# A change to a kernel

A Trainium2 kernel in raw Bass. Each change is traced through the code before it is run; then its result is given, and at the end why.

## The inputs

From the reference program:

~~~python
kernel_name = 'mk_xattn_ffn_d1_seqx_r2_7e6635'
~~~

The reference program's inputs, by name, type and shape:

~~~text
x: float32 [8, 512, 512]
ctx_1024: float32 [8, 77, 512]
mask_BxS_ff1: float32 [8, 512]
mask_BxS2_ik0: int32 [8, 77]
L0_xattn_Ws: float32 [512, 512]
L0_xattn_W: float32 [512, 512]
L0_xattn_w: float32 [512, 1]
L0_xattn_b: float32 [1, 512]
L0_xattn_Wcw: float32 [1, 512]
L0_xattn_bcw: float32 [1]
L0_xattn_Wcb: float32 [1, 512]
L0_xattn_bcb: float32 [1]
L0_ffn_gate_w: float32 [8, 512]
L0_ffn_gate_b: float32 [8]
L0_ffn_w1: float32 [8, 512, 2048]
L0_ffn_b1: float32 [8, 2048]
L0_ffn_w2: float32 [8, 2048, 512]
L0_ffn_b2: float32 [8, 512]
~~~

## The kernel

This version passes the check below. Parts that the changes do not touch are left out, as marked.

~~~python
import concourse.bass as bass
from concourse import mybir
from contextlib import ExitStack
def xattn_moe_kernel(nc, x, ctx, mask, Ws, W, w, b, Wcw, bcw, Wcb, bcb, gate_w, gate_b, w1, b1, w2, b2, out):
    fp32 = mybir.dt.float32
    i32 = mybir.dt.int32
    u32 = mybir.dt.uint32
    f32r = mybir.dt.float32r
    ALU = mybir.AluOpType
    ACT = mybir.ActivationFunctionType
    X = mybir.AxisListType.X
    ds = bass.ds
    P = 128
    B, S, D = x.shape
    T = ctx.shape[1]
    E, _, FF = w1.shape
    DC = D // P
    NI = S // P
    NF = FF // P
    TOK = B * S
# ... lines 21 to 23 left out
    G = 4
# ... lines 25 to 31 left out
    PAY = D + 4
    QF = 2
    NU = NF // QF
    NW = 4
    assert NU % 2 == 0 and NS == NW + 1 and NU >= 4
    buf = nc.dram_tensor("dispatched", (E * CAP, PAY), fp32, kind="Internal").ap()
    out_rows = out.rearrange("b s d -> (b s) d")
    st = ExitStack()
    with st:
        def sb(name, shape, dt=fp32):
            return st.enter_context(nc.sbuf_tensor(name, shape, dt))
        def sem(name):
            return st.enter_context(nc.semaphore(name))
        def phase():
            return st.enter_context(ExitStack())
        def part(stack, name, shape, dt=fp32):
            return stack.enter_context(nc.sbuf_tensor(name, shape, dt))[(slice(None),) * len(shape)]
        b1T = sb("b1T", [P, E * NF])
        tiles_ctl = sb("tiles_ctl", [1, E], i32)
        slot_idx = [sb(f"slot_idx{k}", [P, NI], u32) for k in (0, 1)]
        ident = sb("ident", [P, P])
        triu = sb("triu", [P, P])
        ones = sb("ones", [P, P])
        onesel = sb("onesel", [P, G, G])
        wsel = sb("wsel", [P, G, G])
        w_col = sb("w_col", [P, DC])
# ... lines 58 to 64 stand in the diff
        active = sb("active", [T, B])
        kpos = sb("kpos", [T, 4, B])
        t_index = sb("t_index", [P, 1])
        col_index = sb("col_index", [P, P])
        group_edge = sb("group_edge", [1, B, NG])
        past_edge = sb("past_edge", [1, B, NG])
        counts = sb("counts", [1, 4, B])
        ctl = sb("ctl", [1, 2, B], i32)
        erev = sb("erev", [P, E])
# ... lines 74 to 103 left out
        load_n = sb("load_n", [1, 3, E])
        tile_edge = sb("tile_edge", [1, E, NS - 1])
        past_tile = sb("past_tile", [1, E, NS - 1])
        attention = phase()
        prelude = phase()
        Ws_sb = part(prelude, "Ws_sb", [P, DC, D])
        ctx_sb = part(prelude, "ctx_sb", [T, B, D])
        perm = part(prelude, "perm", [T, B, T])
        wc_wide = part(prelude, "wc_wide", [P, 2, DC, P])
        ctxT = part(prelude, "ctxT", [P, DC, B, T])
# ... lines 114 to 119 stand in the diff
        rho_rows = part(attention, "rho_rows", [G, S])
        z = part(attention, "z", [P, NI, T])
        zs = part(attention, "zs", [P, NI, T])
# ... lines 123 to 137 stand in the diff
        w1s = [part(experts, f"w1s{k}", [P, DC, QF * P]) for k in (0, 1)]
        w2s = [part(experts, f"w2s{k}", [P, QF, D]) for k in (0, 1)]
        xin = part(experts, "xin", [P, 2, NS, PAY])
        hx = [part(experts, f"hx{k}", [P, D]) for k in (0, 1)]
        y_out = part(experts, "y_out", [P, NS, D])
        b2wide = part(experts, "b2wide", [P, 2, D])
        relu_out = part(experts, "relu_out", [P, QF, CAP])
        xh = part(experts, "xh", [P, 2, DC, CAP], f32r)
        xl = part(experts, "xl", [P, 2, DC, CAP], f32r)
        w1h = [part(experts, f"w1h{k}", [P, DC, QF * P], f32r) for k in (0, 1)]
        w1l = [part(experts, f"w1l{k}", [P, DC, QF * P], f32r) for k in (0, 1)]
        w2h = [part(experts, f"w2h{k}", [P, QF, D], f32r) for k in (0, 1)]
        w2l = [part(experts, f"w2l{k}", [P, QF, D], f32r) for k in (0, 1)]
        hh = [part(experts, f"hh{k}", [P, QF, CAP], f32r) for k in (0, 1)]
        hl = [part(experts, f"hl{k}", [P, QF, CAP], f32r) for k in (0, 1)]
        PS = st.enter_context(nc.psum_tensor("PS", [P, 8, 512], fp32))
        bankA = [PS[:, q, :] for q in (0, 1, 6, 7)]
        bankP = [PS[:, 2, :], PS[:, 3, :]]
        bankR = PS[0:G, 2:4, :]
        bankT = PS[:, 4, :]
        bankL = PS[:, 5, :]
        bankY = PS[:, 0:NS, :]
        bankH = [PS[:, 5, :], PS[:, 6, :]]
        bankH4 = PS[:, 7, :]
# ... lines 162 to 165 left out
        s_ldw = sem("small_weights_loaded")
        s_ldW = sem("W_loaded")
        s_x = [sem(f"x_loaded_{n}") for n in range(B)]
        s_blank = sem("slots_blanked")
        s_pre = sem("prelude_dve_step")
        s_preA = sem("prelude_bank_filled")
        s_preF = sem("prelude_bank_read")
        s_preA2 = sem("attended_keys_counted")
        s_perm = sem("permutations_built")
        s_gw = sem("gate_weights_transposed")
        s_gwr = sem("gate_weights_in_sbuf")
        s_wide = sem("wide_columns_built")
# ... lines 178 to 183 stand in the diff
        s_sum = sem("partial_ready")
        s_gch = sem("partial_chain")
        s_hfree = sem("rho_key_done")
        s_rfree = sem("bankR_read")
        s_row = sem("rho_group_transposed")
        s_ep = sem("epilogue_chain")
        s_zs = sem("scores_shifted")
        s_exp = sem("exp_done")
        s_wsin = sem("gates_in_ready")
# ... lines 193 to 198 left out
        s_gsum = sem("exp_sums_ready")
        s_oh = sem("onehot_ready")
        s_cnt = sem("expert_counts_ready")
        s_slot = sem("slots_ready")
        s_store = [sem(f"x2_stored_{k}") for k in (0, 1)]
        s_scat = sem("rows_dispatched")
        s_payfree = sem("payload_dispatched")
# ... lines 206 to 215 left out
        s_tiles = sem("slot_tiles_counted")
# ... lines 217 to 229 left out
        rawL = bankL[:, 0:NI * E].rearrange("p (i e) -> p i e", i=NI)
        cntL = bankL[:, NI * E:3 * NI * E].rearrange("p (q i e) -> p q i e", q=2, i=NI)
# ... lines 232 to 235 left out
        FILLS = [s for p in range(NU // 2 - 1) for s in (p, p + 2)]
        assert sorted(set(FILLS)) == list(range(NS))
        PRE_FILLS = B + 2 + 4 + 2 * DC + 1
        EPI_STEPS = 42
        def wait_apart(engine, semaphore, value):
            value = value if isinstance(value, int) else engine.to_reg(value)
            engine.wait_ge(s_const, 1)
            engine.wait_ge(semaphore, value)
        block = st.enter_context(nc.Block())
        @block.sync
        def _(sp):
# ... lines 247 to 252 left out
            sp.dma_start(W_sb[:, :, :], W.rearrange("(c p) e -> p c e", p=P)).then_inc(s_ldW, 16)
# ... lines 254 to 262 left out
            def batch(bb, k):
                sp.wait_ge(s_x2, bb + 1)
                sp.dma_start(out[bb].rearrange("(i p) d -> p i d", p=P), pay[k][:, :, 0:D]).then_inc(s_store[k], 16)
# ... lines 266 to 272 left out
            def load_rows(e):
                sp.dma_start(xin[:, ds(e % 2, 1), :, :].rearrange("p k s d -> p (k s) d"),
                             buf[ds(e * CAP, CAP), :].rearrange("(s p) d -> p s d", p=P)).then_inc(s_xin, 16)
                sp.dma_start(b2wide[:, ds(e % 2, 1), :].rearrange("p k d -> p (k d)"),
                             b2[ds(e, 1), :].broadcast_to([P, D])).then_inc(s_b2, 16)
            sp.wait_ge(s_slot, B + 1)
            sp.wait_ge(s_scat, B * NI * 16)
            sp.wait_ge(s_tiles, 1)
# ... lines 281 to 306 left out
            sp.wait_ge(s_blank, 16)
        @block.gpsimd
        def _(pool):
            pool.memset(ones[:, :], 1.0).then_inc(s_const, 1)
            pool.memset(ident[:, :], 0.0).then_inc(s_const, 1)
            pool.memset(blank[:, :], 0.0).then_inc(s_const, 1)
            pool.memset(onesel[:, :, :], 0.0).then_inc(s_const, 1)
# ... lines 314 to 326 left out
                      allow_small_or_imprecise_dtypes=True).then_inc(s_const, 1)
            pool.iota(tokid[:, :], pattern=[[P, NI]], base=0, channel_multiplier=1,
                      allow_small_or_imprecise_dtypes=True).then_inc(s_const, 1)
            pool.wait_ge(s_const, 13)
            pool.affine_select(out=ident[:, :], in_=ident[:, :], compare_op=ALU.not_equal, fill=1.0,
                               base=0, pattern=[[-1, P]], channel_multiplier=1).then_inc(s_const, 1)
            pool.affine_select(out=triu[:, :], in_=ones[:, :], compare_op=ALU.is_ge, fill=0.0,
                               base=0, pattern=[[1, P]], channel_multiplier=-1).then_inc(s_const, 1)
# ... lines 335 to 341 stand in the diff
            pool.wait_ge(s_const, 17)
            pool.wait_ge(s_ldw, 9 * 16)
            pool.wait_ge(s_x[B - 1], 16)
# ... lines 345 to 350 stand in the diff
                    pool.indirect_dma_start(buf, bass.IndirectOffsetOnAxis(ap=slot_idx[k][:, i:i + 1], axis=0),
                                            pay[k][:, i, :], None, bounds_check=E * CAP - 1,
                                            oob_is_err=False).then_inc(s_scat, 16)
                pool.wait_ge(s_scat, (bb + 1) * NI * 16)
                pool.sem_inc(s_payfree, 1)
            with pool.Fori(0, HB_) as i:
                for k in (0, 1):
                    batch(2 * i + k, k)
            for k in (0, 1):
                pool.wait_ge(s_store[k], HB_ * 16 + 16)
            with pool.Fori(0, E) as e:
# ... lines 362 to 367 left out
                pool.sem_inc(s_yfree, 1)
        @block.scalar
        def _(act):
            act.dma_start(gw_rows[:, :], gate_w).then_inc(s_ldw, 16)
            act.dma_start(b1rows[:, :], b1.rearrange("e (f p) -> (e f) p", p=P)).then_inc(s_ldw, 16)
            act.dma_start(w_col[:, :], w.rearrange("(c p) o -> p (c o)", p=P),
                          allow_slow_non_contiguous=True).then_inc(s_ldw, 16)
            act.dma_start(b_col[:, :], b.rearrange("o (c p) -> p (o c)", p=P),
                          allow_slow_non_contiguous=True).then_inc(s_ldw, 16)
            act.dma_start(wc_col[:, 0, :], Wcw.rearrange("o (c p) -> p (o c)", p=P),
                          allow_slow_non_contiguous=True).then_inc(s_ldw, 16)
            act.dma_start(wc_col[:, 1, :], Wcb.rearrange("o (c p) -> p (o c)", p=P),
                          allow_slow_non_contiguous=True).then_inc(s_ldw, 16)
# ... lines 381 to 386 stand in the diff
                f += 1
                act.wait_ge(s_preA, f)
                return bankP[(f - 1) % 2]
            for n in range(B):
                bk = filled()
                act.activation(ctxT[:, :, n, :], bk[:, 0:DC * T].rearrange("p (c t) -> p c t", c=DC),
                               ACT.Copy).then_inc(s_preF, 1)
            for hf in (0, 1):
                bk = filled()
                act.activation(z_half(bias_row, hf), bk[:, 0:HB_ * T], ACT.Copy).then_inc(s_preF, 1)
            for which in (cw_row, cb_row):
                for hf in (0, 1):
                    bk = filled()
                    act.activation(z_half(which, hf), bk[:, 0:HB_ * T], ACT.Copy).then_inc(s_preF, 1)
            act.wait_ge(s_ldw, 9 * 16)
# ... lines 402 to 408 left out
            act.activation(b1T[:, :], bk[:, 0:E * NF], ACT.Copy).then_inc(s_preF, 1)
# ... lines 410 to 415 left out
            def batch(bb, k):
                n = act.value_load(ctl[0:1, 0, ds(bb, 1)], min_val=1, max_val=NG)
                k0 = act.value_load(ctl[0:1, 1, ds(bb, 1)], min_val=0, max_val=B * NG)
                wait_apart(act, s_afree, 2 * DC * (bb + 1))
# ... lines 420 to 436 left out
            act.wait_ge(s_tiles, 1)
            def w1_high(j, k, n):
                act.wait_ge(s_w1[k], (n + 1) * 16)
                act.wait_ge(s_up, HP * j + HP)
                act.activation(w1h[k][:, :, :], w1s[k][:, :, :], ACT.Copy).then_inc(s_w1h, 1)
            def w2_high(j, k, n):
                act.wait_ge(s_w2[k], (n + 1) * 16)
                act.wait_ge(s_dn, j + 1)
                act.activation(w2h[k][:, :, :], w2s[k][:, :, :], ACT.Copy).then_inc(s_w2h, 1)
            def hidden(j):
                for m in range(HP):
                    act.wait_ge(s_hl, HP * j + m + 1)
                    wait_apart(act, s_up, HP * (j + 2) + m + 1)
                    for f in ([m] if m < QF else range(QF)):
                        src, cols = (bankH[f], slice(0, WIDE)) if m < QF else                             (bankH4[:, f * P:(f + 1) * P], slice(WIDE, CAP))
                        ins = act.activation(relu_out[:, f, cols], src, ACT.Relu, bias=b1T[:, ds(j * QF + f, 1)])
                    ins.then_inc(s_hf, 1)
            def x_high(fill, e, s, bank):
# ... lines 455 to 463 stand in the diff
                w2_high(e * NU, 0, e * (NU // 2))
            def expert(e, last):
                w1_high(e * NU + 2, 0, e * (NU // 2) + 1)
                hidden(e * NU + 1)
                w2_high(e * NU + 1, 1, e * (NU // 2))
                with act.Fori(0, NU // 2 - 2) as p:
                    j = e * NU + 2 * p + 2
                    n = e * (NU // 2) + p + 1
                    fill = (e + 1) * len(FILLS) + 2 * p
                    w1_high(j + 1, 1, n)
# ... lines 474 to 479 left out
                    w1_high(j + 2, 0, n + 1)
# ... lines 481 to 484 left out
                fill = (e + 2) * len(FILLS) - 2
                w1_high(j + 1, 1, n)
# ... lines 487 to 490 left out
                if not last:
                    x_high(fill + 1, e + 1, NU // 2, 1)
                    w1_high(j + 2, 0, n + 1)
# ... lines 494 to 502 left out
        def _(dve):
            def wait(engine, semaphore, value):
                engine.wait_ge(semaphore, value)
            class Chain:
                def __init__(self, semaphore, base):
                    self.semaphore, self.base, self.n = semaphore, base, 0
                def link(self, ins, apart=False):
                    self.n += 1
                    ins.then_inc(self.semaphore, 1)
                    (wait_apart if apart else wait)(dve, self.semaphore, self.base + self.n)
            dve.sem_inc(s_rfree, 1)
            dve.sem_inc(s_hfree, G)
            dve.sem_inc(s_yr, 1)
            dve.sem_inc(s_up, 2 * HP)
            dve.sem_inc(s_hf, HP)
            dve.sem_inc(s_hl, HP)
            dve.sem_inc(s_dn, 2)
            pre = Chain(s_pre, 0)
            dve.wait_ge(s_mask, 16)
            dve.wait_ge(s_const, 17)
            pre.link(dve.tensor_copy(maskf[:, :], mask_i[:, :]))
            dve.memset(PS[0:G, 3, :], 0.0)
            pre.link(dve.tensor_scalar(active[:, :], maskf[:, :], 0.0, None, ALU.is_gt))
            dve.wait_ge(s_preA2, 1)
            cnt_cum, cnt_all = bankT[0:T, 0:B], bankT[:, B:2 * B]
            pre.link(dve.tensor_copy(kpos[:, 3, :], cnt_cum))
            pre.link(dve.scalar_tensor_tensor(kpos[:, 0, :], bankT[0:T, B:2 * B], t_index[0:T, 0:1], kpos[:, 3, :],
                                              ALU.add, ALU.subtract))
            pre.link(dve.scalar_tensor_tensor(kpos[:, 1, :], kpos[:, 3, :], -1.0, kpos[:, 0, :],
                                              ALU.add, ALU.subtract))
            pre.link(dve.tensor_tensor(kpos[:, 2, :], kpos[:, 1, :], active[:, :], ALU.mult))
            pre.link(dve.tensor_tensor(kpos[:, 3, :], kpos[:, 2, :], kpos[:, 0, :], ALU.add))
            for n in range(B):
                dve.tensor_scalar(maskw[:, n, :], ones[0:T, :], maskf[:, n:n + 1], None, ALU.mult)
                ins = dve.tensor_scalar(perm[:, n, :], col_index[0:T, 0:T], kpos[:, 3, n:n + 1], None, ALU.is_equal)
            ins.then_inc(s_perm, 1)
            pre.link(dve.tensor_copy(counts[:, 0, :], bankT[0:1, B:2 * B]))
            pre.link(dve.tensor_tensor(past_edge[:, :, :], counts[:, 0, :][:, :, None].broadcast_to([1, B, NG]),
                                       group_edge[:, :, :], ALU.is_gt))
            pre.link(dve.tensor_reduce(counts[:, 1, :], past_edge[:, :, :], X, ALU.add))
            pre.link(dve.tensor_scalar(counts[:, 1, :], counts[:, 1, :], 1.0, None, ALU.max))
            pre.link(dve.tensor_tensor_scan(counts[:, 2, :], ones[0:1, 0:B], counts[:, 1, :], 0.0,
                                            ALU.mult, ALU.add))
            pre.link(dve.tensor_tensor(counts[:, 3, :], counts[:, 2, :], counts[:, 1, :], ALU.subtract))
            pre.link(dve.tensor_copy(ctl[:, 0, :], counts[:, 1, :]))
# ... lines 548 to 558 stand in the diff
                chain.link(dve.tensor_scalar(v, var, EPS, None, ALU.add))
                chain.link(dve.tensor_scalar(y_bits, v.bitcast(i32), -0.5, MAGIC, ALU.mult, ALU.add))
                for _ in range(3):
                    chain.link(dve.tensor_tensor(t0, y, y, ALU.mult))
                    chain.link(dve.scalar_tensor_tensor(t1, t0, -0.5, v, ALU.mult, ALU.mult))
                    chain.link(dve.scalar_tensor_tensor(y, t1, 1.5, y, ALU.add, ALU.mult))
                return y, v
            def moments(chain, batches):
                for n in batches:
                    dve.wait_ge(s_x[n], 16)
                    for i in range(NI):
                        ins = dve.bn_stats(ln_st[:, n, i, :], x_all[:, n, i, :])
                chain.link(ins)
                for n in batches:
                    for i in range(NI):
                        ins = dve.bn_aggr(ln_mv[:, n, i, :], ln_st[:, n, i, :])
                chain.link(ins)
                some = slice(batches[0], batches[-1] + 1)
                dve.tensor_copy(mean_x[:, some, :], ln_mv[:, some, :, 0])
                chain.link(dve.tensor_copy(var_x[:, some, :], ln_mv[:, some, :, 1]))
                y, v = rsqrt(chain, rstd_x[:, some, :], var_x[:, some, :], some)
                chain.link(dve.tensor_tensor(std_x[:, some, :], v, y, ALU.mult))
            def one(tensor, n):
                return tensor[:, ds(n, 1), :].rearrange("p b i -> p (b i)")
            def normalise(n):
                for i in range(NI):
                    ins = dve.tensor_scalar(xn[:, i, :], x_all[:, ds(n, 1), i, :].rearrange("p b d -> p (b d)"),
# ... lines 586 to 614 stand in the diff
            dve.tensor_copy(lraw[1][:, 0, :, :], rawL).then_inc(s_lread, 1)
            def groups(bb):
                n = dve.value_load(ctl[0:1, 0, ds(bb, 1)], min_val=1, max_val=NG)
                k0 = dve.value_load(ctl[0:1, 1, ds(bb, 1)], min_val=0, max_val=B * NG)
                with dve.Fori(0, n) as g:
                    kk = k0 + g
                    for t in range(G):
                        dve.wait_ge(s_h, kk * G + t + 1)
                        dve.wait_ge(s_hfree, kk * G + t + 3)
                        chain = Chain(s_gch, kk * 2 * G + 2 * t)
                        part = partial[:, t % 2, :]
                        chain.link(dve.tensor_scalar(part, h_ring[:, t, 1, :], w_col[:, 1:2], None, ALU.mult))
                        chain.link(dve.scalar_tensor_tensor(part, h_ring[:, t, 2, :], w_col[:, 2:3], part,
                                                            ALU.mult, ALU.add))
                        dve.scalar_tensor_tensor(part, h_ring[:, t, 3, :], w_col[:, 3:4], part,
                                                 ALU.mult, ALU.add).then_inc(s_sum, 1)
# ... lines 631 to 639 left out
            def gates_of_experts(bb, k):
                dve.wait_ge(s_lge, bb + 1)
                dve.tensor_reduce(psum_e[:, :], lge[:, :, :], X, ALU.add).then_inc(s_gsum, 1)
                wait_apart(dve, s_gsum, bb + 1)
                dve.reciprocal(pay[k][:, :, D + 2], psum_e[:, :]).then_inc(s_slot, 1)
            def epilogue(bb, ib, k, last):
                ep = Chain(s_ep, bb * EPI_STEPS)
                rT = bankT.rearrange("p (i t) -> p i t", i=NI)[:, :, G:G + T]
                def key_row(r):
                    return r[:, ds(bb, 1), :].broadcast_to([P, NI, T])
                ep.link(dve.tensor_tensor(z[:, :, :], rT, key_row(bias_row), ALU.add))
                ep.link(dve.tensor_reduce(mx[:, :], z[:, :, :], X, ALU.max))
# ... lines 652 to 659 stand in the diff
                ep.link(dve.tensor_tensor(pw[:, 1, :, :], prob[:, :, :], key_row(cb_row), ALU.mult))
                dve.reciprocal(rden[:, :], nd[:, 0, :])
                ep.link(dve.tensor_reduce(nd[:, 1:3, :], pw[:, :, :, :], X, ALU.add))
                dve.tensor_tensor(ws_in[:, :, :], nd[:, 1:3, :], rden[:, None, :].broadcast_to([P, 2, NI]),
                                  ALU.mult).then_inc(s_wsin, 1)
                gates_of_experts(bb, 1 - k)
                mean, var = one(mean_x, bb), one(var_x, bb)
                rstd, std = one(rstd_x.bitcast(fp32), bb), one(std_x, bb)
                gate, shift = ws[:, 0, :], ws[:, 1, :]
                scale, offset, tmp, sq, to_h2 = (affine[:, q, :] for q in range(5))
                dve.wait_ge(s_ws, 2 * bb + 2)
                ep.link(dve.tensor_tensor(tmp, gate, rstd, ALU.mult))
                dve.tensor_scalar(scale, tmp, 1.0, None, ALU.add)
                ep.link(dve.tensor_tensor(sq, tmp, mean, ALU.mult))
                ep.link(dve.tensor_tensor(offset, shift, sq, ALU.subtract))
                dve.wait_ge(s_payfree, bb + 1)
                dve.wait_ge(s_store[k], ib * 16 + 16)
                for i in range(NI):
                    ins = dve.tensor_scalar(pay[k][:, i, 0:D], x_all[:, ds(bb, 1), i, :].rearrange("p b d -> p (b d)"),
                                            scale[:, i:i + 1], offset[:, i:i + 1], ALU.mult, ALU.add)
                ins.then_inc(s_x2, 1)
                ep.link(dve.tensor_tensor(sq, scale, scale, ALU.mult))
                dve.tensor_tensor(pay[k][:, :, D], mean, shift, ALU.add)
                ep.link(dve.tensor_tensor(tmp, sq, var, ALU.mult))
                y, _ = rsqrt(ep, rstd_2[:, :, :], tmp[:, None, :], slice(0, 1))
                y = y.rearrange("p b i -> p (b i)")
                dve.tensor_copy(pay[k][:, :, D + 1], y)
                dve.tensor_copy(pay[k][:, :, D + 3], tokid[:, :])
                ep.link(dve.tensor_tensor(to_h2, scale, y, ALU.mult))
                ep.link(dve.tensor_tensor(to_h2, to_h2, std, ALU.mult))
                raw = lraw[k][:, 0, :, :]
                ep.link(dve.tensor_tensor(lg[:, :, :], raw, to_h2[:, :, None].broadcast_to([P, NI, E]), ALU.mult))
                ep.link(dve.tensor_tensor(lg[:, :, :], lg[:, :, :], gb_row[:, None, :].broadcast_to([P, NI, E]), ALU.add))
                ep.link(dve.tensor_reduce(top[:, 0, :], lg[:, :, :], X, ALU.max))
                top_wide = top[:, 0, :][:, :, None].broadcast_to([P, NI, E])
                dve.tensor_tensor(lgd[:, :, :], lg[:, :, :], top_wide, ALU.subtract).then_inc(s_lgd, 1)
                ep.link(dve.tensor_tensor(eq[:, :, :], lg[:, :, :], top_wide, ALU.is_equal))
                ep.link(dve.tensor_tensor(eq[:, :, :], eq[:, :, :], erev[:, None, :].broadcast_to([P, NI, E]), ALU.mult))
# ... lines 698 to 700 left out
                ep.link(dve.tensor_scalar(pos[:, 3, :], tokid[:, :], float(S), None, ALU.add))
# ... lines 702 to 710 left out
                ep.link(dve.tensor_copy(run[:, 0, :], run[:, NI, :]))
                for i in range(NI):
                    ep.link(dve.tensor_tensor(run[:, i + 1, :], run[:, i, :], tot[:, i, :], ALU.add))
                ep.link(dve.tensor_tensor(cume[:, 0, :, :], cnt, run[:, 0:NI, :], ALU.add))
                ep.link(dve.tensor_tensor(cume[:, 0, :, :], cume[:, 0, :, :], onehot[:, :, :], ALU.mult))
                ep.link(dve.tensor_tensor(cume[:, 1, :, :], onehot[:, :, :],
                                          ebase[:, None, :].broadcast_to([P, NI, E]), ALU.mult))
                ep.link(dve.tensor_reduce(pos[:, 0:2, :], cume[:, :, :, :], X, ALU.add))
                ep.link(dve.tensor_scalar(pos[:, 2, :], pos[:, 0, :], float(CAP), BIG, ALU.is_gt, ALU.mult))
# ... lines 720 to 734 stand in the diff
                groups(B - 2 + k)
                epilogue(B - 2 + k, HB_ - 1, k, True)
            gates_of_experts(B, 1)
            fin = Chain(s_fin, 0)
            fin.link(dve.tensor_copy(load_n[:, 0, :], run[0:1, NI, :]))
# ... lines 740 to 748 stand in the diff
                dve.wait_ge(s_w1h, j + 1)
                dve.tensor_tensor(w1l[k][:, :, :], w1s[k][:, :, :], w1h[k][:, :, :].bitcast(fp32), ALU.subtract)\
                   .then_inc(s_w1l, 1)
            def w2_low(j, k):
                dve.wait_ge(s_w2h, j + 1)
                dve.tensor_tensor(w2l[k][:, :, :], w2s[k][:, :, :], w2h[k][:, :, :].bitcast(fp32), ALU.subtract)\
                   .then_inc(s_w2l, 1)
            def hidden(j, k):
                for m in range(HP):
# ... lines 758 to 763 left out
                    dve.tensor_tensor(low, src, high.bitcast(fp32), ALU.subtract).then_inc(s_hl, 1)
            def x_rows(fill, e, s, b):
                dve.wait_ge(s_xin, (e + 1) * 16)
                if fill is not None:
                    dve.wait_ge(s_xf, fill - 1)
                rows = rows_of(e)
                tile = lambda a, z: rows[:, ds(s, 1), a:z].rearrange("p s d -> p (s d)")
                dve.tensor_scalar(hx[b][:, :], tile(0, D), tile(D, D + 1), tile(D + 1, D + 2),
                                  ALU.subtract, ALU.mult).then_inc(s_hx, 1)
            def x_low(fill, e, s, bank):
                dve.wait_ge(s_xh, fill + 1)
                cols = [q[:, ds(e % 2, 1), :, ds(s * P, P)].rearrange("p k c n -> p (k c) n") for q in (xh, xl)]
                dve.tensor_tensor(cols[1], bankH[bank].rearrange("p (c n) -> p c n", c=DC), cols[0].bitcast(fp32),
                                  ALU.subtract).then_inc(s_xl, 1)
            def residual(e):
# ... lines 779 to 782 left out
                for s in range(NS):
                    dve.scalar_tensor_tensor(y_out[:, s, :], b2e, rows[:, s, D + 2:D + 3], rows[:, s, 0:D],
                                             ALU.mult, ALU.add)
                dve.tensor_copy(out_idx[:, :], rows[:, :, D + 3]).then_inc(s_u, 1)
            def finish(e):
# ... lines 788 to 790 left out
                for s in range(NS):
                    dve.scalar_tensor_tensor(y_out[:, s, :], bankY[:, s, :], rows[:, s, D + 2:D + 3], y_out[:, s, :],
                                             ALU.mult, ALU.add).then_inc(s_yr, 1)
# ... lines 794 to 797 left out
            def expert(e, last):
                def pair(j, fill, p, tail):
                    w1_low(j + 1, 1)
                    if not last:
                        x_rows(fill, e + 1, p, 0)
                        x_rows(fill + 1, e + 1, p + 2, 1)
                    hidden(j, 0)
                    if not last:
                        x_low(fill, e + 1, p, 0)
                    w2_low(j, 0)
                    if not last:
                        x_low(fill + 1, e + 1, p + 2, 1)
# ... lines 810 to 812 left out
                    w2_low(j + 1, 1)
                w1_low(e * NU + 2, 0)
                hidden(e * NU + 1, 1)
                w2_low(e * NU + 1, 1)
                with dve.Fori(0, NU // 2 - 2) as p:
                    pair(e * NU + 2 * p + 2, (e + 1) * len(FILLS) + 2 * p, p, False)
                pair(e * NU + NU - 2, (e + 2) * len(FILLS) - 2, NU // 2 - 2, True)
                residual(e)
# ... lines 821 to 830 stand in the diff
            expert(E - 1, True)
        @block.tensor
        def _(pe):
            pe.wait_ge(s_const, 17)
# ... lines 835 to 845 stand in the diff
                    if not (isinstance(n, int) and n == 0):
                        wait_apart(pe, s_afree, n * 2 * DC - DC + c + 1)
                    for i in range(NI):
# ... lines 849 to 873 stand in the diff
            def bank():
                nonlocal f
                f += 1
                if f > 2:
                    pe.wait_ge(s_preF, f - 2)
                return bankP[(f - 1) % 2]
            for n in range(B):
                bk = bank()
# ... lines 882 to 893 left out
            pe.wait_ge(s_wide, 1)
            pe.wait_ge(s_preF, B)
            for m in (0, 1):
                for hf in (0, 1):
                    bk = bank()
                    for c in range(DC):
                        ins = pe.matmul(bk[:, 0:HB_ * T], wc_wide[:, m, c, :], keys(c, hf),
# ... lines 901 to 903 left out
            for c2 in range(DC):
                for hf in (0, 1):
                    bk = bank()
                    for c in range(DC):
                        ins = pe.matmul(bk[:, 0:HB_ * T], Ws_sb[:, c, c2 * P:(c2 + 1) * P], keys(c, hf),
                                        start=(c == 0), stop=(c == DC - 1))
                    ins.then_inc(s_preA, 1)
            bk = bank()
            pe.transpose(bk[:, 0:E * NF], b1rows[:, :], ident[:, :]).then_inc(s_preA, 1)
# ... lines 913 to 920 stand in the diff
                for i in range(NI):
                    ins = pe.matmul(bankT[:, ds(g * G + i * P, G)], rho_rows[:, i * P:(i + 1) * P],
                                    ident[0:G, 0:G], start=True, stop=True)
                ins.then_inc(s_row, 1)
            def batch(bb, k, last):
                n = pe.value_load(ctl[0:1, 0, ds(bb, 1)], min_val=1, max_val=NG)
                k0 = pe.value_load(ctl[0:1, 1, ds(bb, 1)], min_val=0, max_val=B * NG)
                with pe.Fori(0, n) as g:
# ... lines 929 to 931 left out
                    for t in range(G):
                        wait_apart(pe, s_h, kk * G + t + 1)
                        pe.matmul(bk, wsel[:, t, :], h_ring[:, t, 0, :], start=(t == 0), stop=False)
                        wait_apart(pe, s_sum, kk * G + t + 1)
                        pe.matmul(bk, onesel[:, t, :], partial[:, t % 2, :], start=False,
                                  stop=(t == G - 1)).then_inc(s_hfree, 1)
                        if t == 0:
                            tokens_first(kk + bb, g)
                tokens_first(k0 + n + bb, n)
# ... lines 941 to 960 stand in the diff
                with pe.Else():
                    with pe.If(n < NS):
                        emit(NW)
                    with pe.Else():
                        emit(NS)
            def fill(n, b, j=None):
                pe.wait_ge(s_hx, n + 1)
                if j is None:
# ... lines 969 to 972 left out
                for c in range(DC):
                    ins = pe.transpose(bankH[b][:, c * P:(c + 1) * P], hx[b][:, c * P:(c + 1) * P], ident[:, :])
                ins.then_inc(s_xf, 1)
            def up(e, j, k, n, fills):
# ... lines 977 to 979 left out
                def product(dst, f, a, z):
                    for c in range(DC):
                        for m, (wt, xt) in enumerate(((w1h, xh), (w1h, xl), (w1l, xh))):
                            ins = pe.matmul(dst, wt[k][:, c, f * P:(f + 1) * P],
                                            xt[:, ds(e % 2, 1), c, a:z].rearrange("p k n -> p (k n)"),
# ... lines 985 to 999 left out
            def down(j, k, n, first=False, between=None):
                pe.wait_ge(s_w2l, j + 1)
                pe.wait_ge(s_hl, HP * (j + 2))
                def emit(tiles):
                    for f in range(QF):
                        if f == QF - 1 and between is not None:
                            between()
                        for s in range(tiles):
                            for m, (ht, wt) in enumerate(((hh, w2h), (hh, w2l), (hl, w2h))):
                                ins = pe.matmul(bankY[:, s, :], ht[k][:, f, s * P:(s + 1) * P], wt[k][:, f, :],
# ... lines 1010 to 1013 left out
            def expert(e, last):
                n = pe.value_load(tiles_ctl[0:1, ds(e, 1)], min_val=1, max_val=NS)
                base = (e + 1) * len(FILLS)
# ... lines 1017 to 1028 left out
                if not last:
                    n_next = pe.value_load(tiles_ctl[0:1, ds(e + 1, 1)], min_val=1, max_val=NS)
                    up(e + 1, (e + 1) * NU, 0, n_next, base + len(FILLS))
                down(e * NU + NU - 1, 1, n)
            for m in range(len(FILLS)):
                fill(m, m % 2)
            n_first = pe.value_load(tiles_ctl[0:1, 0:1], min_val=1, max_val=NS)
            up(0, 0, 0, n_first, len(FILLS))
# ... lines 1037 to 1058 left out
~~~

## The check

Each version is built for the chip and then run in the instruction-level simulator with its race detector on. The run must end, and the outputs must be finite and agree with the reference within bounds. A version can fail by a data race, a semaphore race, a deadlock, NaN or inf, wrong values, a read of memory that it has not written, or a refusal by the build. The simulator fills memory that was never written with NaN and refuses most reads of bytes that still belong to an earlier tile.

## Change 1, to the kernel above

~~~diff
--- before.py
+++ after.py
@@ -58,7 +58,8 @@
         b_col = sb("b_col", [P, DC])
         wc_col = sb("wc_col", [P, 2, DC])
         bc_col = sb("bc_col", [P, 2])
-        gwT = sb("gwT", [P, DC, E])
+        gwT_high = sb("gwT_high", [P, DC, E], f32r)
+        gwT_low = sb("gwT_low", [P, DC, E], f32r)
         gb_row = sb("gb_row", [P, E])
         mask_i = sb("mask_i", [T, B], i32)
         maskf = sb("maskf", [T, B])
@@ -114,6 +115,8 @@
         maskw = part(prelude, "maskw", [T, B, P])
         b1rows = part(prelude, "b1rows", [E * NF, P])
         gw_rows = part(prelude, "gw_rows", [E, D])
+        W_sb = part(prelude, "W_sb", [P, DC, D])
+        blank = part(prelude, "blank", [P, PAY])
         prelude.close()
         h_ring = part(attention, "h_ring", [P, G, DC, S])
         partial = part(attention, "partial", [P, 2, S])
@@ -123,15 +126,16 @@
         prob = part(attention, "prob", [P, NI, T])
         pw = part(attention, "pw", [P, 2, NI, T])
         pay = [part(attention, f"pay{k}", [P, NI, PAY]) for k in (0, 1)]
-        W_sb = part(attention, "W_sb", [P, DC, D])
+        W_high = part(attention, "W_high", [P, DC, D], f32r)
+        W_low = part(attention, "W_low", [P, DC, D], f32r)
         xn = part(attention, "xn", [P, NI, D])
-        xnT = part(attention, "xnT", [P, DC, S])
+        xnT_high = part(attention, "xnT_high", [P, DC, S], f32r)
+        xnT_low = part(attention, "xnT_low", [P, DC, S], f32r)
         featT = [part(attention, f"featT{k}", [P, DC, S]) for k in (0, 1)]
         txtT = part(attention, "txtT", [P, DC, B, TP])
         bias_row = part(attention, "bias_row", [P, B, T])
         cw_row = part(attention, "cw_row", [P, B, T])
         cb_row = part(attention, "cb_row", [P, B, T])
-        blank = part(attention, "blank", [P, PAY])
         x_all = part(attention, "x_all", [P, B, NI, D])
         attention.close()
         experts = phase()
@@ -178,6 +182,9 @@
         s_ctl = sem("group_counts_ready")
         s_ln = sem("ln_chain")
         s_xn = sem("xn_ready")
+        s_xnhigh = sem("xnT_high_parts_ready")
+        s_Wsplit = sem("W_split")
+        s_clear = sem("psum_cleared")
         s_afull = sem("bankA_filled")
         s_afree = sem("bankA_read")
         s_h = sem("tanh_ready")
@@ -335,7 +342,6 @@
             pool.affine_select(out=onesel[:, :, :], in_=onesel[:, :, :], compare_op=ALU.not_equal, fill=1.0,
                                base=0, pattern=[[1, G], [-1, G]], channel_multiplier=0).then_inc(s_const, 1)
             pool.memset(blank[:, PAY - 1:PAY], BIG).then_inc(s_const, 1)
-            pool.sem_inc(s_payfree, 2)
             for k in (0, 1):
                 pool.sem_inc(s_store[k], 16)
             pool.sem_inc(s_yfree, 1)
@@ -345,6 +351,7 @@
             pool.dma_start(buf.rearrange("(s p) d -> p s d", p=P),
                            blank[:, None, :].broadcast_to([P, E * NS, PAY])).then_inc(s_blank, 16)
             pool.wait_ge(s_blank, 16)
+            pool.sem_inc(s_payfree, 2)
             def batch(bb, k):
                 wait_apart(pool, s_slot, bb + 2)
                 for i in range(NI):
@@ -381,6 +388,8 @@
             act.dma_start(bc_col[:, 0:1], bcw.rearrange("(a o) -> a o", a=1).broadcast_to([P, 1])).then_inc(s_ldw, 16)
             act.dma_start(bc_col[:, 1:2], bcb.rearrange("(a o) -> a o", a=1).broadcast_to([P, 1])).then_inc(s_ldw, 16)
             act.dma_start(gb_row[:, :], gate_b.rearrange("(a o) -> a o", a=1).broadcast_to([P, E])).then_inc(s_ldw, 16)
+            act.wait_ge(s_ldW, 16)
+            act.activation(W_high[:, :, :], W_sb[:, :, :], ACT.Copy).then_inc(s_Wsplit, 1)
             f = 0
             def filled():
                 nonlocal f
@@ -455,9 +464,9 @@
                 act.wait_ge(s_xf, fill + 1)
                 act.activation(xh[:, ds(e % 2, 1), :, ds(s * P, P)].rearrange("p k c n -> p (k c) n"),
                                bankH[bank].rearrange("p (c n) -> p c n", c=DC), ACT.Copy).then_inc(s_xh, 1)
+            w1_high(0, 0, 0)
             for n, s in enumerate(FILLS):
                 x_high(n, 0, s, n % 2)
-            w1_high(0, 0, 0)
             def first_turn(e):
                 w1_high(e * NU + 1, 1, e * (NU // 2))
                 hidden(e * NU)
@@ -548,11 +557,6 @@
             pre.link(dve.tensor_copy(ctl[:, 1, :], counts[:, 3, :]))
             dve.nop().then_inc(s_ctl, 1)
             pre.link(dve.memset(bankT, 0.0))
-            dve.wait_ge(s_ldw, 9 * 16)
-            for m in (0, 1):
-                for c in range(DC):
-                    dve.tensor_scalar(wc_wide[:, m, c, :], ones[:, :], wc_col[:, m, c:c + 1], None, ALU.mult)
-            dve.tensor_scalar(wsel[:, :, :], onesel[:, :, :], w_col[:, 0:1], None, ALU.mult).then_inc(s_wide, 1)
             def rsqrt(chain, y_bits, var, n):
                 v, t0, t1 = rsq_v[:, n, :], rsq_t[:, 0, n, :], rsq_t[:, 1, n, :]
                 y = y_bits.bitcast(fp32)
@@ -586,29 +590,44 @@
                                             one(mean_x, n)[:, i:i + 1], one(rstd_x.bitcast(fp32), n)[:, i:i + 1],
                                             ALU.subtract, ALU.mult)
                 ins.then_inc(s_xn, 1)
-            def evac_x(n, c):
-                wait_apart(dve, s_afull, n * 2 * DC + c + 1)
-                dve.tensor_copy(xnT[:, c, :], bankA[c]).then_inc(s_afree, 1)
+            def evac_x(n, wait_high):
+                for c in range(DC):
+                    wait_apart(dve, s_afull, n * 2 * DC + c + 1)
+                    dve.tensor_copy(xnT_high[:, c, :], bankA[c]).then_inc(s_xnhigh, 1)
+                for c in range(DC):
+                    wait_high(s_xnhigh, n * DC + c + 1)
+                    dve.tensor_tensor(xnT_low[:, c, :], bankA[c], xnT_high[:, c, :].bitcast(fp32), ALU.subtract)\
+                       .then_inc(s_afree, 1)
             def evac_f(n, k, c):
                 wait_apart(dve, s_afull, n * 2 * DC + DC + c + 1)
                 dve.tensor_copy(featT[k][:, c, :], bankA[c]).then_inc(s_afree, 1)
-            dve.wait_ge(s_gw, 1)
-            dve.tensor_copy(gwT[:, :, :], bankP[1][:, 0:DC * E].rearrange("p (c e) -> p c e", c=DC)).then_inc(s_gwr, 1)
             moments(pre, [0])
             normalise(0)
-            for c in range(DC):
-                evac_x(0, c)
-            moments(pre, list(range(1, B)))
-            normalise(1)
+            dve.wait_ge(s_Wsplit, 1)
+            dve.tensor_tensor(W_low[:, :, :], W_sb[:, :, :], W_high[:, :, :].bitcast(fp32), ALU.subtract)\
+               .then_inc(s_Wsplit, 1)
+            evac_x(0, dve.wait_ge)
+            dve.wait_ge(s_ldw, 9 * 16)
+            for m in (0, 1):
+                for c in range(DC):
+                    dve.tensor_scalar(wc_wide[:, m, c, :], ones[:, :], wc_col[:, m, c:c + 1], None, ALU.mult)
+            dve.tensor_scalar(wsel[:, :, :], onesel[:, :, :], w_col[:, 0:1], None, ALU.mult).then_inc(s_wide, 1)
             for c in range(DC):
                 evac_f(0, 0, c)
+            dve.wait_ge(s_gw, 1)
+            gate_psum = bankP[1][:, 0:DC * E].rearrange("p (c e) -> p c e", c=DC)
+            pre.link(dve.tensor_copy(gwT_high[:, :, :], gate_psum))
+            dve.tensor_tensor(gwT_low[:, :, :], gate_psum, gwT_high[:, :, :].bitcast(fp32), ALU.subtract)\
+               .then_inc(s_gwr, 1)
+            moments(pre, list(range(1, B)))
             dve.wait_ge(s_lraw, 1)
             dve.tensor_copy(lraw[0][:, 0, :, :], rawL).then_inc(s_lread, 1)
+            normalise(1)
             dve.wait_ge(s_preF, B + 2)
             pre.link(dve.tensor_scalar(bias_row[:, :, :], bias_row[:, :, :], -1.0, NEG, ALU.add, ALU.mult))
             dve.wait_ge(s_preF, B + 6)
-            for c in range(DC):
-                evac_x(1, c)
+            evac_x(1, dve.wait_ge)
+            normalise(2)
             for c in range(DC):
                 evac_f(1, 1, c)
             dve.wait_ge(s_lraw, 2)
@@ -652,8 +671,7 @@
                 dve.tensor_tensor(zs[:, :, :], z[:, :, :], mx[:, :][:, :, None].broadcast_to([P, NI, T]),
                                   ALU.subtract).then_inc(s_zs, 1)
                 if not last:
-                    for c in range(DC):
-                        evac_x(bb + 2, c)
+                    evac_x(bb + 2, lambda semaphore, value: wait_apart(dve, semaphore, value))
                 dve.wait_ge(s_exp, bb + 1)
                 dve.tensor_reduce(nd[:, 0, :], prob[:, :, :], X, ALU.add)
                 ep.link(dve.tensor_tensor(pw[:, 0, :, :], prob[:, :, :], key_row(cw_row), ALU.mult))
@@ -720,15 +738,16 @@
                 ep.link(dve.scalar_tensor_tensor(pos[:, 3, :], pos[:, 0, :], -1.0, pos[:, 1, :], ALU.add, ALU.add))
                 dve.tensor_tensor(slot_idx[k][:, :], pos[:, 3, :], pos[:, 2, :], ALU.add)
                 if not last:
-                    for c in range(DC):
+                    evac_f(bb + 2, k, 0)
+                    normalise((bb + 3) % B)
+                    for c in range(1, DC):
                         evac_f(bb + 2, k, c)
                 assert ep.n == EPI_STEPS, ep.n
             dve.sem_inc(s_row, 1)
+            dve.wait_ge(s_blank, 16)
             dve.memset(lgd[:, :, :], 0.0).then_inc(s_lgd, 1)
             with dve.Fori(0, HB_ - 1) as i:
                 for k in (0, 1):
-                    dve.wait_ge(s_afull, 2 * DC * (2 * i + k + 1) + DC)
-                    normalise(2 * i + k + 2)
                     groups(2 * i + k)
                     epilogue(2 * i + k, i, k, False)
             for k in (0, 1):
@@ -740,9 +759,8 @@
             fin.link(dve.tensor_tensor(past_tile[:, :, :], load_n[:, 0, :][:, :, None].broadcast_to([1, E, NS - 1]),
                                        tile_edge[:, :, :], ALU.is_gt))
             fin.link(dve.tensor_reduce(load_n[:, 1, :], past_tile[:, :, :], X, ALU.add))
-            fin.link(dve.tensor_scalar(tiles_ctl[:, :], load_n[:, 1, :], 1.0, None, ALU.add))
-            fin.link(dve.memset(PS[:, :, :], 0.0))
-            dve.sem_inc(s_tiles, 1)
+            dve.tensor_scalar(tiles_ctl[:, :], load_n[:, 1, :], 1.0, None, ALU.add).then_inc(s_tiles, 1)
+            dve.memset(PS[:, :, :], 0.0).then_inc(s_clear, 1)
             def rows_of(e):
                 return xin[:, ds(e % 2, 1), :, :].rearrange("p k s d -> p (k s) d")
             def w1_low(j, k):
@@ -821,10 +839,12 @@
                 if not last:
                     first_turn(e + 1)
                 finish(e)
-            for n, s in enumerate(FILLS):
-                x_rows(n if n > 1 else None, 0, s, n % 2)
-                x_low(n, 0, s, n % 2)
             w1_low(0, 0)
+            for n in range(len(FILLS) + 1):
+                if n < len(FILLS):
+                    x_rows(n if n > 1 else None, 0, FILLS[n], n % 2)
+                if n > 0:
+                    x_low(n - 1, 0, FILLS[n - 1], (n - 1) % 2)
             first_turn(0)
             with dve.Fori(0, E - 1) as e:
                 expert(e, False)
@@ -835,11 +855,6 @@
             pe.wait_ge(s_pre, 2)
             pe.matmul(bankT[0:T, 0:B], triu[0:T, 0:T], active[:, :], start=True, stop=True)
             pe.matmul(bankT[:, B:2 * B], ones[0:T, :], active[:, :], start=True, stop=True).then_inc(s_preA2, 1)
-            gate_cols = bankP[1]
-            pe.wait_ge(s_ldw, 9 * 16)
-            for c in range(DC):
-                ins = pe.transpose(gate_cols[:, c * E:(c + 1) * E], gw_rows[:, c * P:(c + 1) * P], ident[0:E, 0:E])
-            ins.then_inc(s_gw, 1)
             def transposed(n):
                 pe.wait_ge(s_xn, n + 1)
                 for c in range(DC):
@@ -849,25 +864,32 @@
                         ins = pe.transpose(bankA[c][:, i * P:(i + 1) * P], xn[:, i, c * P:(c + 1) * P], ident[:, :])
                     ins.then_inc(s_afull, 1)
             def raw_logits(n):
-                wait_apart(pe, s_afree, n * 2 * DC + DC)
                 if not (isinstance(n, int) and n == 0):
                     pe.wait_ge(s_lread, n)
+                wait_apart(pe, s_afree, n * 2 * DC + DC)
                 for i in range(NI):
-                    for c in range(DC):
-                        ins = pe.matmul(bankL[:, i * E:(i + 1) * E], xnT[:, c, i * P:(i + 1) * P], gwT[:, c, :],
-                                        start=(c == 0), stop=(c == DC - 1))
+                    for m, (xt, gt) in enumerate(((xnT_high, gwT_high), (xnT_low, gwT_high), (xnT_high, gwT_low))):
+                        for c in range(DC):
+                            ins = pe.matmul(bankL[:, i * E:(i + 1) * E], xt[:, c, i * P:(i + 1) * P], gt[:, c, :],
+                                            start=(m == 0 and c == 0), stop=(m == 2 and c == DC - 1))
                 ins.then_inc(s_lraw, 1)
-            def project(chunks):
+            def project(n, chunks):
+                wait_apart(pe, s_afree, n * 2 * DC + DC)
                 for c2 in chunks:
-                    for c in range(DC):
-                        ins = pe.matmul(bankA[c2], W_sb[:, c, c2 * P:(c2 + 1) * P], xnT[:, c, :],
-                                        start=(c == 0), stop=(c == DC - 1))
+                    for m, (wt, xt) in enumerate(((W_high, xnT_high), (W_low, xnT_high), (W_high, xnT_low))):
+                        for c in range(DC):
+                            ins = pe.matmul(bankA[c2], wt[:, c, c2 * P:(c2 + 1) * P], xt[:, c, :],
+                                            start=(m == 0 and c == 0), stop=(m == 2 and c == DC - 1))
                     ins.then_inc(s_afull, 1)
             transposed(0)
+            pe.wait_ge(s_Wsplit, 2)
+            project(0, range(DC))
+            pe.wait_ge(s_ldw, 9 * 16)
+            for c in range(DC):
+                ins = pe.transpose(bankP[1][:, c * E:(c + 1) * E], gw_rows[:, c * P:(c + 1) * P], ident[0:E, 0:E])
+            ins.then_inc(s_gw, 1)
             pe.wait_ge(s_gwr, 1)
-            pe.wait_ge(s_ldW, 16)
             raw_logits(0)
-            project(range(DC))
             pe.wait_ge(s_ctx, 16)
             pe.wait_ge(s_perm, 1)
             f = 0
@@ -913,8 +935,8 @@
             assert f == PRE_FILLS
             pe.wait_ge(s_preF, PRE_FILLS)
             transposed(1)
+            project(1, range(DC))
             raw_logits(1)
-            project(range(DC))
             pe.wait_ge(s_ctl, 1)
             def tokens_first(copy, g):
                 wait_apart(pe, s_rfree, copy + 2)
@@ -941,20 +963,21 @@
                 if not last:
                     transposed(bb + 2)
                     raw_logits(bb + 2)
-                    project(range(DC - 1))
+                    project(bb + 2, range(DC - 2))
                 pe.wait_ge(s_oh, bb + 1)
                 pe.wait_ge(s_lread, bb + 2)
                 oh = onehot[:, :, :].rearrange("p i e -> p (i e)")
                 pe.matmul(bankL[:, NI * E:2 * NI * E], triu[:, :], oh, start=True, stop=True)
                 pe.matmul(bankL[:, 2 * NI * E:3 * NI * E], ones[:, :], oh, start=True, stop=True).then_inc(s_cnt, 1)
                 if not last:
-                    project([DC - 1])
+                    project(bb + 2, range(DC - 2, DC))
             with pe.Fori(0, HB_ - 1) as i:
                 for k in (0, 1):
                     batch(2 * i + k, k, False)
             for k in (0, 1):
                 batch(B - 2 + k, k, True)
             pe.wait_ge(s_tiles, 1)
+            pe.wait_ge(s_clear, 1)
             def by_tiles(n, emit):
                 with pe.If(n < NW):
                     emit(NW - 1)
~~~

### Trace

1. Hunks in order.
- `gwT` becomes `gwT_high` and `gwT_low`, both f32r.
- `W_sb` and `blank` move from `attention` to the end of `prelude`.
- `W_high`/`W_low` replace `W_sb` in attention; `xnT` becomes a high/low pair.
- New semaphores `s_xnhigh`, `s_Wsplit`, `s_clear`.
- Pool: `sem_inc(s_payfree, 2)` moves behind `wait_ge(s_blank, 16)`.
- Act: builds `W_high` after `s_ldW`; `w1_high(0, 0, 0)` goes ahead of the `x_high` loop.
- DVE: prelude reordered; `evac_x` in two passes; `normalise` moved into the epilogue; wait on `s_blank`; `s_tiles` carried by the `tiles_ctl` write, the PS memset on `s_clear`; start of the experts reordered.
- PE: gate transposes after `project(0)`; three-term products in `raw_logits` and `project`; wait on `s_clear`.

2. Shapes. `bankA` has four banks, so DC = 4 and D = 512; `bankT` viewed as `(i t)` with `i*P` offsets gives NI = 4, S = 512. B = E = 8 is taken as a working case, and T is kept symbolic.

3. Overlay of `W_sb` and `blank`. Prelude tensors ahead of `W_sb` take 8192 + 16384 + 32T + 4096 + 128T + 4096 + 512 + 2048 = 35328 + 160T bytes. `W_sb` ends at 43520 + 160T and `blank` at 45584 + 160T. In attention, `h_ring` 32768, `partial` 4096 and `rho_rows` 2048 reach 38912; `z`, `zs`, `prob`, `pw` add 80T; `pay` adds 16512, so `W_high` begins at 55424 + 80T. It meets `blank` only for T above 123. At T = 64, `W_sb` is 45568–53760, `blank` 53760–55824, `pay[0]` 44032–52288, `pay[1]` 52288–60544. Both moved tensors lie under `pay`, and `W_high` lies clear of them.

4. Can DVE write `pay` while the blank DMA still reads? The first writer is `gates_of_experts(bb, 1 - k)`, at bb = 0 into `pay[1]`, and it stands ahead of the `s_payfree` wait. The moved `sem_inc` alone would not cover it. The new `dve.wait_ge(s_blank, 16)` ahead of the batch loop does. The Trainium skill states that only the full 16 means all of a DMA's data has landed, and 16 is waited for. Pool's DMA waits on `s_ldw` and `s_x` only, so no cycle forms. `W_sb` is read by Act (DVE waits `s_Wsplit` ≥ 1) and by DVE itself in the `W_low` op, whose increment PE waits for (`s_Wsplit` 2) ahead of `project(0)`; DVE waits for the `s_afull` of `project(0)` in `evac_f(0, 0, c)`, before any `pay` write.

5. `s_Wsplit`: can another increment meet DVE's wait for 1? DVE's own increment follows that wait, so only Act can supply it. PE waits for 2, which needs both. Act waits `s_ldW` 16 first, and DVE inherits that order.

6. Space. Attention grows by 8192 + 8192 − 2064 bytes, plus 128 outside it. With T = TP = 64 its sum is 60544 + 16384 + 8192 + 16384 + 16384 + 8192 + 6144 + 65536 = 197760. Against about 212992 usable, 15232 stay for persistent tensors, whose printed members are a few KiB. Lines 74 to 103 are left out, so the total cannot be closed; it remains a risk of refusal.

7. Prelude order, looking for a cycle.
- PE: `transposed(0)`, wait `s_Wsplit` 2, `project(0)` (`s_afree` 4), gate transposes, wait `s_gwr`, `raw_logits(0)`.
- DVE: `normalise(0)`, `W_low`, `evac_x(0)` (`s_afree` 1–4), `wc_wide`, `evac_f(0)` (`s_afull` 5–8), wait `s_gw`, gate copy, `s_gwr`, moments, wait `s_lraw` 1, `normalise(1)`.

Each DVE wait on PE is fed by PE work that, of DVE, needs only earlier work. PE's `s_wide` is met before `s_gw` is waited for. PE's next need is `s_xn` 2, given by `normalise(1)` before DVE waits on `s_preF`. No cycle.

8. `bankP[1]`. The DVE memset of `PS[0:G, 3, :]` precedes the `active` op whose link gives `s_pre` 2, and PE waits for that. Both gate reads complete before `s_gwr`, and fills begin after it. The `pre` chain gains a link ahead of the later moments. The only absolute wait printed on `s_pre` is 2, which comes earlier; left-out lines cannot be checked.

9. `evac_x`. For n = 0 the high copies raise `s_xnhigh` to 1..4, and the low ops wait for c + 1. For bb = 0, n = 2: waits 9..12 and `s_afull` 17..20. For n = 7: `s_xnhigh` 29..32. Bank c is freed only by its low op, and `project` waits for all DC of them. The low op has one PSUM input (`bankA[c]`) and one SBUF input, which is legal for DVE.

10. Is `xnT_high` overwritten while PE reads it? The copy waits for the `s_afull` of `transposed(n)`, issued after `raw_logits(n-1)` and `project(n-1)`. The Trainium skill states that matmuls start and complete in program order, so those reads are finished. `raw_logits(1)` now follows `project(1)`, but still precedes `transposed(2)`.

11. `xn` and the removed wait on `s_afull`. `normalise(1)` follows `evac_x(0)`, `normalise(2)` follows `evac_x(1)`, and in the epilogue `normalise((bb + 3) % B)` follows `evac_x(bb + 2)`, which has waited for every transpose of that batch. `transposed(2)` needs `s_xn` 3, given ahead of the loop; bb = 0 gives 4 for `transposed(3)`. At bb = 5 the index is 8 % 8 = 0: a surplus write of `xn` that nobody reads. The register modulo has the same form as the `e % 2` in use.

12. Middle batch on PE: `transposed(bb+2)`, `raw_logits`, two chunks, count matmuls, two chunks. DVE gives `evac_x(bb+2)` before its counts and takes `evac_f(bb+2, k, 0)` after them. Chunks 2 and 3 need nothing later from DVE. No cycle. The three-term groups each start once and stop once, and groups in `bankL` run one after another, so a later start clears bits only of finished groups.

13. f32r operands: all are written as f32r by Act or DVE, as `w1h` and `xl` are. The dropped low-by-low term is the same omission the experts make. A changed top expert for a near tie is the only value risk.

14. Experts. `s_tiles` rises before the PS memset ends. Which users of PSUM are released early? Act's first work is `w1_high`, SBUF only; `x_high` waits `s_xf` from PE, and PE waits `s_clear`. `w1h` and `w1l` fall near the old `featT`, whose uses ended before the last epilogue finished.

15. Start loop on DVE: `w1_low` waits `s_w1h` 1; Act gives that first, its `s_up` wait being met by the seed `2 * HP`. Then rows 0; rows 1, low 0; rows 2 (needs `s_xf` 1), low 1; and so on to low 5. `fill(2)` reuses `bankH[0]`, which low 0 has released already. The bank waits in lines 969 to 972 are left out, but this order suits a wait on either the previous fill or the one before it.

16. Weighing. No printed line gives a fault. The riskiest new access is the write of `pay[1]` over `blank` by `gates_of_experts`, closed by `dve.wait_ge(s_blank, 16)`. What remains is the space total and left-out waits. The forecast is that the version passes.

Verdict before the run: it passes the check (chance of passing: 82 in 100).

### Result

The version passed the check.

## Why change 1 passed

A near version failed with a data race:

~~~text
RaceCondition: Single-core race (core 0)
WRITE(pay1) without proper synchronization with prior op READ(blank) that updates slots_blanked to 16, but this WRITE only waited on slots_blanked >= 0. The prior op is SDMA packets on SWDGE queue 0 (qPoolDynamic) engines 0,1,2,3,4,5,6,7,8,9,10,11,12,13,14,15 (#0 on engine 0).
Prior Instruction I-347 :  PL DMACopy wait:S[x_loaded_7]>=16 out=[dt.float32@dispatched_set:[[516, 128], [66048, 40], [1, 516]]] in=[dt.float32@blank_set:[[516, 128], [0, 40], [1, 516]]] queue=qPoolDynamic mode=Copy oob_is_err=True cce_op=AluOpType.bypass single_packet=False ant_dge_precooked=False  update:S[slots_blanked]+=16
[cut]
~~~

From that version to this one:

~~~diff
--- before.py
+++ after.py
@@ -745,4 +745,5 @@
                 assert ep.n == EPI_STEPS, ep.n
             dve.sem_inc(s_row, 1)
+            dve.wait_ge(s_blank, 16)
             dve.memset(lgd[:, :, :], 0.0).then_inc(s_lgd, 1)
             with dve.Fori(0, HB_ - 1) as i:
~~~

The moved `blank` is now the last prelude tensor, and the attention phase reuses those bytes. With DC = 4, B = 8 and T = 77, and counted from where both phases begin in each partition, `blank` is bytes 55840–57904 and `pay[1]` is 53376–61632. In the kernel before the change, `blank` was an attention tensor allocated beside `pay`, so that layout kept them apart.

The weak point is the first write of `pay[1]`. At bb = 0, `gates_of_experts(bb, 1 - k)` writes its column D + 2, ahead of `dve.wait_ge(s_payfree, bb + 1)`. Moving `pool.sem_inc(s_payfree, 2)` behind Pool's blank wait therefore does not cover it. `dve.wait_ge(s_blank, 16)` ahead of the batch loop does.

The near version lacks only that line. Its message pairs WRITE(pay1) with READ(blank) by I-347, the DMA that fills `dispatched`, and says the write waited on `slots_blanked >= 0`. The writing instruction is not named in what is printed; likely it is the reciprocal in `gates_of_experts`.

The rule that a reuse must wait for the earlier read comes from the message. That only the full 16 means the DMA is finished is the Trainium skill's DMA page. Behaviour on a chip was not run.

The trace in hindsight. The forecast was right. Step 4 decided it: it found the early writer of `pay[1]`, saw that the `s_payfree` move does not cover it, and named the closing wait.

Two side claims are false. Step 4: "waits on `s_ldw` and `s_x` only"; `pool.wait_ge(s_const, 17)` stands there too. Step 7: "PE's next need is `s_xn` 2"; `s_ctx`, `s_perm`, `s_wide` and `s_preF` waits come first. Neither makes a cycle.

The message's count of 40 and `x_loaded_7` fit the assumed E = B = 8 with NS = 5. The pass settles the space total of step 6, which assumed T = TP = 64, and for this check the left-out waits in steps 8 and 15.

To carry over. When a tensor that a DMA reads moves into a phase whose bytes are reused, find each engine's first write to every overlapping tensor, including one-column writes ahead of the buffer's own free wait, and check that it is ordered behind the DMA's read, for example by its engine's own wait for the full 16 or through the signal of an engine that has waited for it.
